# A change to a kernel

A Trainium2 kernel in raw Bass. Each change is traced through the code before it is run; then its result is given, and at the end why.

## The inputs

From the reference program:

~~~python
kernel_name = 'mk_adaln_d1_jaxref_r4_08cac4'
~~~

The reference program's inputs, by name, type and shape:

~~~text
L0_attn_X: float32 [2, 2048, 512]
L0_attn_S_n: float32 [2, 512]
L0_attn_W_Q: float32 [512, 512]
L0_attn_hh_b: float32 [512]
L0_attn_gn_weight: float32 [512]
L0_attn_gn_bias: float32 [512]
L0_ffn_lut: float32 [16]
L0_ffn_gate_idx: int32 [1376, 512]
L0_ffn_up_idx: int32 [1376, 512]
L0_ffn_down_idx: int32 [512, 1376]
L0_c: float32 [2, 512]
L0_wmod: float32 [512, 3072]
~~~

## The kernel

This version passes the check below. Parts that the changes do not touch are left out, as marked.

~~~python
from contextlib import ExitStack, contextmanager
import numpy as np
import concourse.bass as bass
from concourse import mybir
F32 = mybir.dt.float32
F16 = mybir.dt.float16
I32 = mybir.dt.int32
ALU = mybir.AluOpType
ACT = mybir.ActivationFunctionType
AX = mybir.AxisListType.X
RMAX = bass.bass_isa.ReduceOp.max
P = 128
BATCH, T, C = 2, 2048, 512
BLK = 512
A = BLK // P
K = C // P
NB = T // BLK
F = 1376
J = -(-F // P)
F_LAST = F - (J - 1) * P
GRP, GSZ = 32, 16
ROPE = 64
S = 2
# ... lines 24 to 35 left out
class Steps:
# ... lines 37 to 43 left out
    def step(self, ins):
        self.mark(ins)
        self.wait()
# ... lines 47 to 54 left out
def reach(eng, sem, value):
    if not isinstance(value, int) or value > 0:
        eng.wait_ge(sem, value)
def build(nc, x, wq, hh_b, gn_w, gn_b, lut, idx, c_t, wmod, cos, sin, out):
# ... lines 59 to 63 left out
    with ExitStack() as ctx:
        def sb(name, shape, dt):
            return ctx.enter_context(nc.sbuf_tensor(name, shape, dt))
        def sem(name):
            return ctx.enter_context(nc.semaphore(name))
        w_all = sb("w_all", [P, 2 * NCH * BLK], F16)
        W = [w_all[:, h * NCH * BLK:(h + 1) * NCH * BLK] for h in range(2)]
        MOD_AT = (0, 8, NCH, 16, NCH + 16, NCH + 24)
        DIAG_AT = 24
        mod_w = [w_all[:, at * BLK:at * BLK + 2 * K * C].bitcast(F32).rearrange("p (k n) -> p k n", k=K)
                 for at in MOD_AT]
        diag = w_all[:, DIAG_AT * BLK:DIAG_AT * BLK + V * P].rearrange("p (v n) -> p v n", v=V)
        hid = [sb(f"hid{h}", [P, J * S * BLK], F16) for h in range(2)]
        h2 = [sb(f"h2_{h}", [P, S, K, BLK], F16) for h in range(2)]
        work = sb("work", [P, 2 * A * C], F32)
        H = work[:, 0:A * C].rearrange("p (a n) -> p a n", a=A)
        hq_all = work[:, A * C:2 * A * C].bitcast(F16)
        hq = [hq_all[:, h * K * BLK:(h + 1) * K * BLK].rearrange("p (k n) -> p k n", k=K) for h in range(2)]
        R = [sb(f"R{i}", [P, A * C], F32) for i in range(2)]
        xa = sb("xa", [P, A, C], F32)
        h32 = sb("h32", [P, 2, BLK], F32)
        sq = sb("sq", [P, 2, BLK], F32)
        WQ = [sb(f"WQ{h}", [P, K, C], F16) for h in range(2)]
        cosT = sb("cosT", [P, T // P * (ROPE // 2)], F32)
        sinT = sb("sinT", [P, T // P * (ROPE // 2)], F32)
        hhS = sb("hhS", [P, C], F32)
        gaB = sb("gaB", [P, BATCH, C], F32)
        gbB = sb("gbB", [P, BATCH, C], F32)
        sg = sb("sg", [P, S, BLK], F32)
# ... lines 93 to 106 left out
        gs = sb("gs", [P, 4, A * GRP], F32)
        col = sb("col", [P, 16], F32)
        hd = sb("hd", [P, S, BLK], F32)
        ps = ctx.enter_context(nc.psum_tensor("ps", [P, 8 * BLK], F32))
        def bank(i):
            return ps[:, i * BLK:(i + 1) * BLK]
        GU, TB, QY = (0, 1, 2, 3), (4, 5), (6, 7)
        def part(t, i):
            return t[:, i * BLK:(i + 1) * BLK]
        mod_rows = [hd[0:32, 0], hd[0:32, 1], sg[0:32, 0]]
        cT = sg[:, 1, 0:K * 32].rearrange("p (k n) -> p k n", k=K)
        onehot = [hid[i][:, 0:LUT * BLK].rearrange("p (v h n) -> p v h n", v=V, h=2) for i in range(2)]
        idx_sum = [hid[i][:, LUT * BLK:(LUT + 4) * BLK].bitcast(I32).rearrange("p (h n) -> p h n", h=2)
                   for i in range(2)]
        idx16 = [hid[i][:, (LUT + 4) * BLK:(LUT + 6) * BLK].rearrange("p (h n) -> p h n", h=2) for i in range(2)]
# ... lines 122 to 124 left out
        bit = [sq[:, i].bitcast(I32) for i in range(2)]
        mask = [xa[:, i].bitcast(I32) for i in range(3)]
        pairs = [[part(work, g) for g in range(8)], [part(R[g // 4], g % 4) for g in range(8)]]
        (c_wqmax, c_wqall, c_sq, c_isq, c_s, c_is, c_sh, c_kappa, c_kappa2, c_e, c_tmp) = \
# ... lines 129 to 145 left out
        h32_ready = sem("h32_ready"); hi_ready = sem("hi_ready"); lo_ready = sem("lo_ready")
        q_ready = sem("q_ready"); q_taken = sem("q_taken"); pre_tanh = sem("pre_tanh"); tanh_ready = sem("tanh_ready")
        centered = sem("centered"); squared = sem("squared"); sq_summed = sem("sq_summed")
# ... lines 149 to 157 left out
        y_ready = sem("y_ready"); o_ready = sem("o_ready")
# ... lines 159 to 161 left out
        def idx_converted(eng, w):
            if w in POOL_IDX:
                eng.wait_ge(idx16_late, POOL_IDX.index(w) + 1)
            else:
                reach(eng, idx16_ready, w + 1 - (len(POOL_IDX) if w > POOL_IDX[-1] else 0))
# ... lines 167 to 171 left out
        def _(sp):
            def load_x(src, m):
                reach(sp, xt_ready, K * m)
# ... lines 175 to 180 left out
            def load_idx(w, par):
# ... lines 182 to 187 left out
                else:
                    reach(sp, idx_used, w - 1 - SUMMED)
                    sp.dma_start(idx_sel[par], idx[w] if isinstance(w, int) else
                                 idx[bass.ds(w, 1)].squeeze(0)).then_inc(idx_in[par], 16)
# ... lines 192 to 199 left out
            sp.dma_start(hhS[:], hh_b.partition_broadcast(P)).then_inc(const_in, 16)
# ... lines 201 to 212 left out
            sp.dma_start(cosT[:], cos).then_inc(rope_in, 16)
            sp.dma_start(sinT[:], sin).then_inc(rope_in, 16)
# ... lines 215 to 222 left out
            for q in range(NB):
                if 0 < q < NB - 1:
                    load_x(x_toks[0, q + 1], q + 1)
                if q + 1 < NB:
                    reach(sp, x2_out, 16 * q)
                    load_rows((q + 1) % 2, rows_of_block(0, q + 1))
                last = q == NB - 1
                if last:
# ... lines 231 to 235 left out
                for w in range(AHEAD * (q + 1) + (q == 0), AHEAD * (q + 2) - last):
# ... lines 237 to 240 left out
                if not last:
# ... lines 242 to 254 left out
            sp.wait_ge(lo_ready, K * (LN_B[1] + 1))
# ... lines 256 to 264 left out
            def out_rows_of(g, s, first):
                blk = g * S + s
                with sp.Fori(first, first + A // 2) as q:
                    sp.wait_ge(o_ready, blk * A + q + 1)
                    sp.dma_start(out_rows[blk // NB, blk % NB, :, bass.ds(q, 1), :].squeeze(1),
                                 R[R_D[blk] % 2][:, bass.ds(q * C, C)]).then_inc(y_out[R_D[blk] % 2], 16)
# ... lines 271 to 285 left out
            for g in range(G):
# ... lines 287 to 289 left out
                if g == 1:
                    for q in range(NB):
# ... lines 292 to 295 left out
                        if q + 1 < NB:
# ... lines 297 to 299 left out
                            reach(sp, x2_out, 16 * n)
# ... lines 301 to 312 left out
        def _(pool):
# ... lines 314 to 318 left out
            nc.gpsimd.tensor_tensor(esel[:], ident[:, 0:HALF], ident[:, HALF:P], ALU.add).then_inc(esel_ready, 1)
            pool.wait_ge(esel_ready, 1)
            pool.wait_ge(lut_split, 1)
            for h in range(2):
                for v_ in range(V):
                    ins = nc.gpsimd.tensor_scalar(diag[:, v_, h * HALF:(h + 1) * HALF], esel[:],
                                                  lutQ[:, h, v_:v_ + 1], None, ALU.mult)
# ... lines 326 to 328 left out
            def half_idx(w, par):
                reach(pool, onehot_ready, w - 1)
                pool.wait_ge(idx_in[par], (w - par) * 16 + 32)
                nc.gpsimd.tensor_scalar(idx16[par], idx_sum[par], shift[:], None, ALU.add).then_inc(idx16_late, 1)
            def split_lo(m, hi, lo, halves=(0, 1)):
                for k in (2 * h + i for h in halves for i in range(2)):
                    pool.wait_ge(hi_ready, K * m + k + 1)
                    nc.gpsimd.tensor_tensor(lo[:, k], h32[:, k % 2], hi[:, k], ALU.subtract).then_inc(lo_ready, 1)
            def some_pairs(w, par):
                pool.wait_ge(bit_ready, w - SUMMED + 1)
                pool.wait_ge(w_built, w - 1)
                for g in range(POOL_PAIRS):
                    ins = nc.gpsimd.tensor_scalar(pairs[par][g], bit[par], lutD[:, g:g + 1],
                                                  lutS[:, 2 * g:2 * g + 1], ALU.mult, ALU.add)
                ins.then_inc(pool_pairs, 1)
            def table_lo(w, par):
                pool.wait_ge(w_hi, w - SUMMED + 1)
                hi, lo = (W[h][:, bass.ds(w * BLK, BLK)] for h in range(2))
                nc.gpsimd.tensor_tensor(lo, pairs[par][0], hi, ALU.subtract).then_inc(w_built, 1)
            def add_bias_rows(n, b):
# ... lines 349 to 351 left out
                nc.gpsimd.dma_start(R[r][:], bias_dram[b], accum_op=ALU.add).then_inc(rows_added[r], 16)
# ... lines 353 to 366 left out
            for u in range(S * J):
                at = u * BLK
                pool.wait_ge(hid_hi_ready, u + 1)
                nc.gpsimd.tensor_tensor(hid[1][:, at:at + BLK], hd[:, u % S], hid[0][:, at:at + BLK],
                                        ALU.subtract).then_inc(hid_ready, 1)
# ... lines 372 to 387 left out
        def _(act):
            def norm(m, x_=xa):
                ls = ln_sb[:, m % 2]
                act.wait_ge(ln_stats, m + 1)
                for a in range(A):
                    ins = nc.scalar.activation(x_[:, a], x_[:, a], ACT.Identity,
                                               bias=ls[:, 3, a:a + 1], scale=ls[:, 2, a:a + 1])
                ins.then_inc(xn_ready, 1)
            def affine(m, scale, shift, b, dest, dest_free, banks=TB, halves=(0, 1)):
                for k2 in (2 * h for h in halves):
                    for k in (k2, k2 + 1):
                        act.wait_ge(xt_ready, K * m + k + 1)
                        reach(act, lo_ready, K * m + max(k - 1, 0))
                        nc.scalar.activation(h32[:, k % 2], bank(banks[k % len(banks)]), ACT.Identity,
                                             bias=vec[:, shift, k, b:b + 1], scale=vec[:, scale, k, b:b + 1]) \
                          .then_inc(h32_ready, 1)
                    for k in (k2, k2 + 1):
                        act.wait_ge(h32_ready, K * m + k + 1)
# ... lines 406 to 418 stand in the diff
                reach(act, hd_ready, u - 1)
                nc.scalar.activation(sg[:, s], bank(GU[2 * s]), ACT.Silu, scale=c_is).then_inc(silu_ready, 1)
            def silu_last(g, s):
                u = (g * J + J - 1) * S + s
                act.wait_ge(gu_ready, u + 1)
                reach(act, hd_ready, u - 1 + s)
                y = s * HALF
                nc.scalar.activation(sg[HALF:P, s], bank(GU[2 * s])[0:HALF], ACT.Silu, scale=c_is[HALF:P])
                nc.scalar.activation(sg[y + Q4:y + 2 * Q4, 0], bank(GU[1])[y:y + Q4], ACT.Silu,
                                     scale=c_is[y:y + Q4]).then_inc(silu_ready, 1)
            def hid_hi(g, j, s):
                u = (g * J + j) * S + s
                act.wait_ge(hd_ready, u + 1)
                nc.scalar.activation(hid[0][:, bass.ds((j * S + s) * BLK, BLK)], hd[:, s], ACT.Copy) \
                  .then_inc(hid_hi_ready, 1)
            def half_idx(w, par):
                reach(act, onehot_ready, w - 1)
                act.wait_ge(idx_in[par], (w - par) * 16 + 32)
                nc.scalar.activation(idx16[par], idx_sum[par], ACT.Identity, bias=shift[:]).then_inc(idx16_ready, 1)
            def summed_out(w, par):
                act.wait_ge(w_sum, w + 1)
                for half in range(2):
                    rows = slice(half * HALF, (half + 1) * HALF)
                    for h in range(2):
                        ins = nc.scalar.activation(W[h][rows, bass.ds(w * BLK, BLK)],
                                                   bank(GU[2 * par + half])[h * HALF:(h + 1) * HALF], ACT.Copy)
                ins.then_inc(w_built, 1)
            def pair_tables(w, par):
                act.wait_ge(bit_ready, w - SUMMED + 1)
                act.wait_ge(w_built, w - 1)
                for g in range(POOL_PAIRS, 8):
                    ins = nc.scalar.activation(pairs[par][g], bit[par], ACT.Identity,
                                               bias=lutS[:, 2 * g:2 * g + 1], scale=lutD[:, g:g + 1])
# ... lines 452 to 454 left out
            def make_bias(b):
                for k in range(K):
                    ins = nc.scalar.activation(bias_rows[b][:, k * C:(k + 1) * C], gaB[:, b], ACT.Copy,
                                               scale=gnb[:, k:k + 1])
                ins.then_inc(bias_rows_ready, 1)
            def copy_mod(n, sections):
                act.wait_ge(mod_mm, n + 1)
                for i in (s % 3 for s in sections):
                    ins = nc.scalar.activation(mod_rows[i], bank(QY[1])[32 * i:32 * (i + 1)], ACT.Copy)
                ins.then_inc(mod_copied, 1)
            copy_mod(0, (SA, CA))
            norm(0)
            act.wait_ge(lut_split, 1)
            half_idx(0, 0)
            act.wait_ge(vec_ready, 1)
            affine(0, CA, SA, 0, hq[0], lambda: None, halves=(0,))
            copy_mod(1, (GA,))
            affine(0, CA, SA, 0, hq[0], lambda: None, halves=(1,))
            half_idx(1, 1)
            half_idx(2, 0)
            def attn_block(q, last):
# ... lines 476 to 492 stand in the diff
                if not last:
                    affine(q + 1, CA, SA, 0, hq[0], lambda: act.wait_ge(q_ready, A * q + A))
                    half_idx(w + 5, 1)
                else:
                    half_idx(w + 4, 0)
                    copy_mod(2, (SB, CB, GB))
                summed_out(w + 2, 0)
                if not last:
                    summed_out(w + 3, 1)
                    half_idx(w + 6, 0)
            for q in range(NB - 1):
                attn_block(q, False)
            make_bias(1)
            attn_block(NB - 1, True)
            act.wait_ge(bias_out, 16 * BATCH)
            w = AHEAD * NB
            act.wait_ge(x2_out, 16 * NB)
            norm(LN_B[0])
            summed_out(w - 1, 1)
# ... lines 512 to 514 left out
            norm(LN_B[1], xb)
            half_idx(w + 3, 1)
            summed_out(w, 0)
            affine(LN_B[0], CB, SB, 0, h2[0][:, 0], lambda: None, halves=(1,))
            half_idx(w + 4, 0)
            summed_out(w + 1, 1)
            affine(LN_B[1], CB, SB, 0, h2[0][:, 1], lambda: None, halves=(0,))
            half_idx(w + 5, 1)
            summed_out(w + 2, 0)
            affine(LN_B[1], CB, SB, 0, h2[0][:, 1], lambda: None, halves=(1,))
            for i in range(3, 6):
                summed_out(w + i, i % 2)
# ... lines 527 to 542 left out
                    for s in range(S):
                        silu(g, j, s)
                        hid_hi(g, j, s)
            def gate_units_last(g):
                for s in range(S):
                    silu_last(g, s)
                    hid_hi(g, J - 1, s)
            for g in range(G):
                if g == 1:
                    norm(LN_A[NB])
                    gate_units(g, 0, 1)
                    affine(LN_A[NB], CA, SA, 1, hq[0], lambda: None)
                    gate_units(g, 1, 2)
                    def attn_unit_silu(q, i):
                        silu(g, 2 + 2 * q + i // S, i % S)
                    def attn_unit_hi(q, i):
# ... lines 559 to 576 stand in the diff
                    for q in range(NB - 1):
                        attn_block(q, False)
                    attn_block(NB - 1, True)
                    gate_units_last(g)
                if g > 1:
                    gate_units(g, 0, J - 1)
                    gate_units_last(g)
                if g + 1 < G:
                    for s in range(S):
                        blk = (g + 1) * S + s
                        norm(LN_B[blk])
                        affine(LN_B[blk], CB, SB, blk // NB, h2[0][:, s], lambda: None, GU)
        @block.vector
        def _(dve):
            steps = Steps(dve, dstep)
            step = steps.step
# ... lines 593 to 595 left out
            def rsqrt(x_, t_, y_, masks_par=None):
                steps.mark(v.tensor_scalar(y_.bitcast(I32), x_.bitcast(I32), -0.5, RSQRT_SEED, ALU.mult, ALU.add))
                for i in range(9):
# ... lines 599 to 601 left out
                    if i % 3 == 0:
                        ins = v.tensor_tensor(t_, y_, y_, ALU.mult)
                    elif i % 3 == 1:
                        ins = v.scalar_tensor_tensor(t_, t_, -0.5, x_, ALU.mult, ALU.mult)
                    else:
                        ins = v.scalar_tensor_tensor(y_, t_, 1.5, y_, ALU.add, ALU.mult)
                    steps.mark(ins)
                steps.wait()
            def stats(m, x_=xa, masks_par=None):
                if x_ is xa:
                    late = not isinstance(m, int) or m > LN_B[1]
                    dve.wait_ge(x_in, 16 * m + (0 if late else 16))
                else:
                    dve.wait_ge(x_in_h, 16)
                for a in range(A):
                    ins = v.bn_stats(st[:, a], x_[:, a])
                step(ins)
                alone()
                for a in range(A):
                    ins = v.bn_aggr(mv[:, a], st[:, a])
                step(ins)
                ls = ln_sb[:, m % 2]
                reach(dve, xn_ready, m - 1)
                step(v.tensor_scalar(ls[:, 0], mv[:, :, 1], EPS, None, ALU.add))
# ... lines 626 to 662 stand in the diff
                rsqrt(gs[:, 1], gs[:, 2], gs[:, 3], masks_par)
                r = gs[:, 3].rearrange("p (a g) -> p a g", a=A)
                ga = vec[:, GA, :, b].unsqueeze(2).broadcast_to((P, A, GRP))
                step(v.tensor_tensor(r, r, ga, ALU.mult))
                Hg = H.rearrange("p a (g e) -> p (a g) e", e=GSZ)
                v.tensor_tensor(Hg, Hg, gs[:, 3].unsqueeze(2).broadcast_to((P, A * GRP, GSZ)), ALU.mult) \
                 .then_inc(g_ready, 1)
            def residual(n, r, to=()):
                dve.wait_ge(rows_added[r], 16 * (n // 2 + 1))
                for k in range(K):
                    Rk = R[r][:, k * C:(k + 1) * C]
                    dve.wait_ge(gt_ready, K * n + k + 1)
                    v.scalar_tensor_tensor(to[k] if k < len(to) else Rk, bank(TB[k % 2]), gnw[:, k:k + 1], Rk, ALU.mult, ALU.add) \
                     .then_inc(x2_ready, 1)
            def masks(w, par):
# ... lines 678 to 680 left out
            def masks_free(w):
                reach(dve, w_sum, w - 1)
# ... lines 683 to 690 left out
            def build_chunk(w, par, more=True):
# ... lines 692 to 700 left out
                for level, span in ((0, 1), (1, 2), (2, 4)):
                    alone()
                    for at in range(0, 8, 2 * span):
                        ins = v.copy_predicated(g[at], mask[level], g[at + span])
                    step(ins)
                v.tensor_scalar(W[0][:, bass.ds(w * BLK, BLK)], g[0], 1.0, None, ALU.mult).then_inc(w_hi, 1)
            def hidden(g, j, s):
                u = (g * J + j) * S + s
                reach(dve, hid_ready, u - 1)
                dve.wait_ge(silu_ready, u + 1)
                v.scalar_tensor_tensor(hd[:, s], bank(GU[2 * s + 1]), c_kappa, sg[:, s], ALU.mult, ALU.mult) \
                 .then_inc(hd_ready, 1)
            def hidden_last(g, s):
                u = (g * J + J - 1) * S + s
                reach(dve, hid_ready, u - 1)
                dve.wait_ge(silu_ready, u + 1)
                y = s * HALF + Q4
                v.scalar_tensor_tensor(hd[HALF:P, s], bank(GU[2 * s])[HALF:P], c_kappa[HALF:P], sg[HALF:P, s],
                                       ALU.mult, ALU.mult)
                v.scalar_tensor_tensor(hd[Q4:HALF, s], bank(GU[1])[y:y + Q4], c_kappa[y:y + Q4], sg[y:y + Q4, 0],
                                       ALU.mult, ALU.mult).then_inc(hd_ready, 1)
            def hid_lo(g, j, s):
                u = (g * J + j) * S + s
                dve.wait_ge(hid_hi_ready, u + 1)
                at = bass.ds((j * S + s) * BLK, BLK)
                v.tensor_tensor(hid[1][:, at], hd[:, s], hid[0][:, at], ALU.subtract).then_inc(hid_ready, 1)
            def down_out(g, s, q, b, par):
# ... lines 728 to 730 left out
                step(v.scalar_tensor_tensor(hd[:, par], bank(QY[par]), c_kappa2, gbB[:, b], ALU.mult, ALU.mult))
                Rq = R[r][:, bass.ds(q * C, C)]
                v.tensor_tensor(Rq, hd[:, par], Rq, ALU.add).then_inc(o_ready, 1)
            dve.wait_ge(const_in, 80)
            gs2 = gs[:, 2]
            def magnitude(dst, src):
                step(v.tensor_scalar(dst.bitcast(I32), src.bitcast(I32), 0x7FFFFFFF, None, ALU.bitwise_and))
            def exponent(dst, src, lowest, highest):
                step(v.tensor_scalar(dst.bitcast(I32), src.bitcast(I32), 0x7F800000, None, ALU.bitwise_and))
                step(v.tensor_scalar(dst.bitcast(I32), dst.bitcast(I32), lowest * EXP1, highest * EXP1,
                                     ALU.max, ALU.min))
            def field(dst, src, times, plus):
                step(v.tensor_scalar(dst.bitcast(I32), src.bitcast(I32), float(times), plus * EXP1,
                                     ALU.mult, ALU.add))
            tmp16 = gs[:, 0, 0:LUT]
            magnitude(tmp16, lutS[:])
            step(v.tensor_reduce(c_tmp, tmp16, axis=AX, op=ALU.max))
# ... lines 748 to 752 left out
            step(v.tensor_tensor(c_kappa, c_is, c_sh, ALU.mult))
            step(v.tensor_tensor(c_kappa2, c_is, c_tmp, ALU.mult))
            step(v.tensor_scalar(lutS[:], lutS[:], c_s, None, ALU.mult))
            lp = lutS.rearrange("p (g e) -> p e g", e=2)
            v.tensor_tensor(lutD[:], lp[:, 1], lp[:, 0], ALU.subtract)
            step(v.tensor_scalar(lut16[:], lutS[:], 1.0, None, ALU.mult))
            step(v.tensor_scalar(lutH[:, 0], lut16[:], 1.0, None, ALU.mult))
            step(v.tensor_tensor(lutH[:, 1], lutS[:], lutH[:, 0], ALU.subtract))
# ... lines 761 to 766 left out
            stats(0)
            dve.wait_ge(wq_in, 16)
            magnitude(wq_s, wq_f32)
            v.tensor_reduce(c_wqmax, wq_s, axis=AX, op=ALU.max).then_inc(wq_max, 1)
            vps = bank(QY[1])[:, 0:5 * K * BATCH].rearrange("p (s k b) -> p s k b", s=5, k=K)
            dve.wait_ge(vec_mm, 1)
            v.tensor_copy(vec[:, SA], vps[:, SA])
            v.tensor_scalar(vec[:, CA], vps[:, CA], 1.0, None, ALU.add).then_inc(vec_ready, 1)
# ... lines 775 to 777 left out
            field(c_isq, c_sq, -1, 254)
            v.tensor_scalar(hhS[:], hhS[:], c_sq, None, ALU.mult)
            step(v.tensor_scalar(wq_s, wq_f32, c_sq, None, ALU.mult))
            step(v.tensor_scalar(WQ[0].rearrange("p k n -> p (k n)"), wq_s, 1.0, None, ALU.mult))
            v.tensor_tensor(WQ[1].rearrange("p k n -> p (k n)"), wq_s, WQ[0].rearrange("p k n -> p (k n)"),
                            ALU.subtract).then_inc(wq_ready, 1)
            gate_ps = bank(GU[3])[:, 0:5 * K * BATCH].rearrange("p (s k b) -> p s k b", s=5, k=K)
            def gate_of(dst, src, tmp, tmp2):
                v.tensor_scalar(tmp, src, 0.0, 2.0, ALU.is_ge, ALU.mult)
                magnitude(tmp2, src)
                step(v.tensor_scalar(tmp2, tmp2, 0.25, None, ALU.max))
                return v.scalar_tensor_tensor(dst, tmp, 1.0, tmp2, ALU.subtract, ALU.mult)
# ... lines 790 to 792 left out
                m = mod_rows[GA]
                gate_of(m, m, mod_rows[SA], mod_rows[CA]).then_inc(gate_made, 1)
            def gates_of_attn():
                dve.wait_ge(vec_mm, 2)
                v.tensor_copy(vec[:, GA], gate_ps[:, GA])
                for b in range(BATCH):
                    dve.wait_ge(row_mm, b + 1)
                    ins = v.tensor_copy(gaB[:, b], bank(GU[b]))
                ins.then_inc(row_ready, 1)
            masks(0, 0)
            gate_rows(1)
            def scales_of_ffn():
                dve.wait_ge(vec_mm, 3)
                v.tensor_copy(vec[:, SB], vps[:, SB])
                v.tensor_scalar(vec[:, CB], vps[:, CB], 1.0, None, ALU.add).then_inc(vec_ready, 1)
# ... lines 808 to 825 stand in the diff
                else:
                    masks_free(w + 3)
                    group_scale(q, 0, 1)
                    masks(w + 4, 0)
                if last:
                    dve.wait_ge(xt_ready, K * NB)
                    dve.wait_ge(x2_out, 16 * (NB - 1))
                residual(q, half, (xa[:, A - 1], xb[:, A - 1]) if last else ())
            for q in range(NB):
                attn_block(q, q % 2, q == NB - 1)
            w = AHEAD * NB
            dve.wait_ge(x2_ready, K * NB)
            masks_free(w - 1)
            stats(LN_B[0], xa, 1)
            scales_of_ffn()
            gate_rows(2)
            masks_free(w)
            stats(LN_B[1], xb, 0)
            for i in range(1, 6):
                masks(w + i, i % 2)
            for b in range(BATCH):
                dve.wait_ge(row_mm, BATCH + b + 1)
                ins = v.tensor_copy(gbB[:, b], bank(QY[b]))
            step(ins)
# ... lines 850 to 860 left out
            for h in range(2):
                ins = v.memset(W[h][0:P - F_LAST, (NCH - 1) * BLK:], 0.0)
# ... lines 863 to 865 left out
                    for s in range(S):
                        hidden(g, j, s)
                        hid_lo(g, j, s)
            def gate_units_last(g):
                for s in range(S):
                    hidden_last(g, s)
                    hid_lo(g, J - 1, s)
            for g in range(G):
                b = g * S // NB
                if g == 1:
                    stats(LN_A[NB])
                    gate_units(g, 0, 2)
                    def attn_hidden(q, i):
                        hidden(g, 2 + 2 * q + i // S, i % S)
                    def attn_lo(q, i):
# ... lines 881 to 894 stand in the diff
                        residual(n, half)
                        attn_hidden(q, 3); attn_lo(q, 3)
                    for q in range(NB):
                        attn_block(q, q % 2, q == NB - 1)
                    gate_units_last(g)
                if g > 1:
                    gate_units(g, 0, J - 1)
                    gate_units_last(g)
                for s in range(S):
                    blk, nxt = g * S + s, (g + 1) * S + s
                    if g + 1 < G:
                        stats(LN_B[nxt])
                    dve.wait_ge(hid_ready, (g + 1) * J * S)
                    dve.wait_ge(rows_in[R_D[blk] % 2], 16 * (R_D[blk] // 2 + 1))
                    with steps.loop(0, A // 2, 2) as i:
                        for par in range(2):
                            down_out(g, s, 2 * i + par, b, par)
        @block.tensor
        def _(pe):
            def transpose_x(m, a_blocks, x_=xa, banks=TB, halves=(0, 1)):
                pe.wait_ge(xn_ready, m + 1)
                for k in (2 * h + i for h in halves for i in range(2)):
                    if k == 0:
                        reach(pe, h32_ready, K * m)
                        reach(pe, x2_ready, K * a_blocks)
                    if k >= len(banks):
                        pe.wait_ge(h32_ready, K * m + k - 1)
                    for a in range(A):
# ... lines 923 to 933 stand in the diff
                                                   start=(k == 0 and i == 0), stop=(k == K - 1 and i == 2))
                    ins.then_inc(q_ready, 1)
            def transpose_g(n, m):
                pe.wait_ge(g_ready, n + 1)
                pe.wait_ge(h32_ready, K * (m + 1))
                for k in range(K):
                    if k >= 2:
                        pe.wait_ge(x2_ready, K * n + k - 1)
                    for a in range(A):
                        ins = nc.tensor.transpose(bank(TB[k % 2])[:, a * P:(a + 1) * P],
                                                  H[:, a, k * P:(k + 1) * P], ident[:])
                    ins.then_inc(gt_ready, 1)
            def sum_chunk(w, par, first=False):
                pe.wait_ge(onehot_ready, w + 1)
                reach(pe, w_built, w if first else w - 1)
                for half in range(2):
                    for v_ in range(V):
                        ins = nc.tensor.matmul(bank(GU[2 * par + half]), diag[:, v_], onehot[par][:, v_, half],
                                               start=v_ == 0, stop=v_ == V - 1)
                ins.then_inc(w_sum, 1)
            def gate_up(g, j, s):
                u = (g * J + j) * S + s
                reach(pe, hd_ready, u - 1)
                for t in range(2):
                    for k in range(K):
                        for i, (wp, hp) in enumerate(SPLIT):
                            at = (2 * j + t) * BLK + k * P
                            ins = nc.tensor.matmul(bank(GU[2 * s + t]), W[wp][:, bass.ds(at, P)], h2[hp][:, s, k],
                                                   start=(k == 0 and i == 0), stop=(k == K - 1 and i == 2))
                ins.then_inc(gu_ready, 1)
            def gate_up_last(g):
                X, Y = (2 * J - 2) * BLK, (2 * J - 1) * BLK
                for s in range(S):
                    u = (g * J + J - 1) * S + s
                    reach(pe, hd_ready, u - 1)
                    for k in range(K):
                        for i, (wp, hp) in enumerate(SPLIT):
                            ins = nc.tensor.matmul(bank(GU[2 * s]), W[wp][:, X + k * P:X + (k + 1) * P],
                                                   h2[hp][:, s, k], start=(k == 0 and i == 0),
                                                   stop=(k == K - 1 and i == 2))
                    if s == 0:
                        for k in range(K):
                            for i, (wp, hp) in enumerate(SPLIT):
                                for y in range(S):
                                    ins = nc.tensor.matmul(bank(GU[1])[y * HALF:(y + 1) * HALF],
# ... lines 979 to 982 left out
            def down(g, s, q, par, first=False):
                d = (g * S + s) * A + q
                reach(pe, o_ready, d - 1 if g or s or par else d)
                for j in range(J):
                    if first and j == J - 1:
                        pe.wait_ge(hid_ready, (g + 1) * J * S - S + s + 1)
                    for i, (wp, hp) in enumerate(SPLIT):
                        at = (j * S + s) * BLK + q * P
                        w_at = (2 * J + j) * BLK
                        ins = nc.tensor.matmul(bank(QY[par]), hid[hp][:, bass.ds(at, P)], W[wp][:, w_at:w_at + BLK],
                                               start=(j == 0 and i == 0), stop=(j == J - 1 and i == 2))
                ins.then_inc(y_ready, 1)
            def mod_product(sections):
                for s in sections:
                    i = s % 3
                    pe.wait_ge(mod_in[s], 16)
                    for k in range(K):
                        ins = nc.tensor.matmul(bank(QY[1])[32 * i:32 * (i + 1)],
# ... lines 1001 to 1003 left out
            def mod_vec(n, sections, to=QY[1]):
                pe.wait_ge(mod_copied, n + 1)
                for s in sections:
                    for kb in range(K):
                        at = (s * K + kb) * BATCH
                        ins = nc.tensor.transpose(bank(to)[:, at:at + BATCH],
# ... lines 1010 to 1012 left out
            def mod_row(s, banks):
                pe.wait_ge(gate_made, s // 3 + 1)
                for b in range(BATCH):
                    nc.tensor.matmul(bank(banks[b]), ident[0:BATCH, b:b + 1].broadcast_to((BATCH, P)),
                                     mod_rows[s % 3][0:BATCH], start=True, stop=True) \
                      .then_inc(row_mm, 1)
            pe.wait_ge(silu_c, 1)
            pe.wait_ge(id_ready, 1)
            mod_product((SA, CA))
            mod_vec(0, (SA, CA))
            pe.wait_ge(vec_ready, 1)
            transpose_x(0, 0, halves=(0,))
            mod_product((GA,))
            transpose_x(0, 0, halves=(1,))
            pe.wait_ge(wq_ready, 1)
            pe.wait_ge(diag_ready, 1)
# ... lines 1029 to 1041 stand in the diff
                    mod_product((SB, CB, GB))
                    transpose_g(q, q)
                else:
                    transpose_x(q + 1, q)
                sum_chunk(w + 2, 0)
                if last:
                    mod_vec(2, (SB, CB))
                if not last:
                    sum_chunk(w + 3, 1)
                    transpose_g(q, q + 1)
            attn_block(0, gates=True)
            with pe.Fori(1, NB - 1) as q:
                attn_block(q)
            attn_block(NB - 1, last=True)
            w = AHEAD * NB
            sum_chunk(w - 1, 1)
# ... lines 1058 to 1065 left out
            mod_row(GB, QY)
# ... lines 1067 to 1069 left out
            for g in range(G):
                if g == 0:
                    for s in range(S):
                        pe.wait_ge(lo_ready, K * (LN_B[s] + 1))
                        gate_up(g, 0, s)
                    with pe.Fori(1, J - 1) as j:
                        pe.wait_ge(w_built, 2 * j + 2)
                        for s in range(S):
                            gate_up(g, j, s)
                    pe.wait_ge(w_built, 2 * J)
                    gate_up_last(g)
                    pe.wait_ge(w_built, NCH + 1)
                else:
                    pe.wait_ge(lo_ready, K * (LN_B[S * g + 1] + 1))
                if g == 1:
                    gate_up(g, 0, 0)
                    gate_up(g, 0, 1)
                    gate_up(g, 1, 0)
                    transpose_x(LN_A[NB], NB)
# ... lines 1089 to 1096 stand in the diff
                        gate_up(g, 3 + 2 * q, 0)
                        gate_up(g, 3 + 2 * q, 1)
                        transpose_g(n, m if last else m + 1)
                    with pe.Fori(0, NB - 1) as q:
                        attn_block(q, False)
                    attn_block(NB - 1, True)
                    gate_up_last(g)
                if g > 1:
                    with pe.Fori(0, J - 1) as j:
                        for s in range(S):
                            gate_up(g, j, s)
                    gate_up_last(g)
                pe.wait_ge(hid_ready, (g + 1) * J * S - S)
                for s in range(S):
                    down(g, s, 0, 0, True)
# ... lines 1112 to 1118 left out
def chunks(gate_idx, up_idx, down_idx):
    full, half = (J - 1) * P, (J - 1) * P + HALF
    both = lambda first, end: [gate_idx[first:end], up_idx[first:end]]
    rows = [part for j in range(J - 1) for part in both(j * P, (j + 1) * P)]
    rows += both(full, half) + both(half, F) + [np.zeros((HALF, C), gate_idx.dtype)]
    gate_up = np.concatenate(rows).reshape(2 * J, P, K, P).transpose(0, 3, 2, 1).reshape(2 * J, P, BLK)
    down_t = np.ascontiguousarray(down_idx.T)
    pad = np.zeros((J * P - F, C), down_t.dtype)
    down = np.concatenate([down_t[:full], pad, down_t[half:], down_t[full:half]]).reshape(J, P, K * P)
    return np.concatenate([gate_up, down])
def rope_tables():
    e = (np.arange(0, ROPE, 2, dtype=np.float32) / np.float32(ROPE)).astype(np.float64)
    inv_freq = (1 / (np.float64(10000) ** e).astype(np.float32)).astype(np.float32)
    angle = np.arange(T, dtype=np.float32)[:, None] * inv_freq[None, :]
    lay = lambda a: np.ascontiguousarray(
        a.astype(np.float32).reshape(T // P, P, ROPE // 2).transpose(1, 0, 2).reshape(P, -1))
    return lay(np.cos(angle.astype(np.float64))), lay(np.sin(angle.astype(np.float64)))
def kernel(**inputs):
# ... lines 1137 to 1145 left out
    aps = {k: nc.dram_tensor(f"{k}_dram", v.shape, mybir.dt.from_np(v.dtype), kind="ExternalInput").ap()
# ... lines 1147 to 1151 left out
~~~

## The check

Each version is built for the chip and then run in the instruction-level simulator with its race detector on. The run must end, and the outputs must be finite and agree with the reference within bounds. A version can fail by a data race, a semaphore race, a deadlock, NaN or inf, wrong values, a read of memory that it has not written, or a refusal by the build. The simulator fills memory that was never written with NaN and refuses most reads of bytes that still belong to an earlier tile.

## Change 1, to the kernel above

~~~diff
--- before.py
+++ after.py
@@ -406,13 +406,15 @@
                         if k == 0:
                             dest_free()
                         nc.scalar.activation(dest[:, k], h32[:, k % 2], ACT.Copy).then_inc(hi_ready, 1)
-            def tanh(n, a):
-                act.wait_ge(pre_tanh, A * n + a + 1)
-                nc.scalar.activation(H[:, a], H[:, a], ACT.Tanh, scale=c_isq).then_inc(tanh_ready, 1)
-            def square(n, a):
-                act.wait_ge(centered, A * n + a + 1)
-                reach(act, sq_summed, A * n + max(a - 1, 0))
-                nc.scalar.activation(sq[:, a % 2], H[:, a], ACT.Square).then_inc(squared, 1)
+            def tanh(n, pair):
+                a = 2 * pair
+                act.wait_ge(pre_tanh, A * n + a + 2)
+                nc.scalar.activation(H[:, a:a + 2], H[:, a:a + 2], ACT.Tanh, scale=c_isq).then_inc(tanh_ready, 2)
+            def square(n, pair):
+                a = 2 * pair
+                act.wait_ge(centered, A * n + a + 2)
+                reach(act, sq_summed, A * n + a)
+                nc.scalar.activation(sq[:], H[:, a:a + 2], ACT.Square).then_inc(squared, 2)
             def silu(g, j, s):
                 u = (g * J + j) * S + s
                 act.wait_ge(gu_ready, u + 1)
@@ -476,17 +478,18 @@
                 w = AHEAD * q
                 tanh(q, 0)
                 half_idx(w + 3, 1)
-                tanh(q, 1); square(q, 0); tanh(q, 2); square(q, 1)
+                if q:
+                    if not last:
+                        norm(q + 1)
+                    summed_out(w, 0)
+                tanh(q, 1)
+                square(q, 0)
                 if q == 0:
-                    tanh(q, 3)
                     act.wait_ge(row_ready, 1)
                     make_bias(0)
-                if not last:
                     norm(q + 1)
-                if q:
-                    tanh(q, 3)
-                summed_out(w, 0)
-                square(q, 2); square(q, 3)
+                    summed_out(w, 0)
+                square(q, 1)
                 if not last:
                     half_idx(w + 4, 0)
                 summed_out(w + 1, 1)
@@ -559,18 +562,18 @@
                         hid_hi(g, 2 + 2 * q + i // S, i % S)
                     def attn_block(q, last):
                         n, m = NB + q, LN_A[NB] + q
-                        tanh(n, 0); tanh(n, 1); square(n, 0); tanh(n, 2); square(n, 1)
+                        tanh(n, 0)
                         if not last:
                             norm(m + 1)
-                        tanh(n, 3)
                         attn_unit_silu(q, 0)
-                        square(n, 2)
+                        tanh(n, 1)
+                        square(n, 0)
                         attn_unit_silu(q, 1)
                         for h in range(2):
                             if not last:
                                 affine(m + 1, CA, SA, 1, hq[0], lambda: act.wait_ge(q_ready, A * n + A), halves=(h,))
                             if h == 0:
-                                square(n, 3)
+                                square(n, 1)
                         attn_unit_hi(q, 0); attn_unit_hi(q, 1)
                         for i in range(2, 2 * S):
                             attn_unit_silu(q, i); attn_unit_hi(q, i)
@@ -626,37 +629,41 @@
                 rsqrt(ls[:, 0], ls[:, 1], ls[:, 2], masks_par)
                 v.scalar_tensor_tensor(ls[:, 3], mv[:, :, 0], -1.0, ls[:, 2], ALU.mult, ALU.mult) \
                  .then_inc(ln_stats, 1)
-            def rope_relu(n, q, a):
+            def rope_relu(n, q, pair):
+                a, half = 2 * pair, ROPE // 2
                 reach(dve, pre_tanh, A * n + a)
-                dve.wait_ge(q_ready, A * n + a + 1)
-                Q = bank(QY[a % 2])
-                half = ROPE // 2
+                reach(dve, sq_summed, A * n)
+                dve.wait_ge(q_ready, A * n + a + 2)
+                Q = ps[:, QY[0] * BLK:(QY[0] + 2) * BLK].rearrange("p (a n) -> p a n", a=2)
                 at = (q * A + a) * half
-                cs, sn = cosT[:, bass.ds(at, half)], sinT[:, bass.ds(at, half)]
-                Qr = Q[:, 0:ROPE].rearrange("p (i e) -> p e i", e=2)
-                rot2 = gs2[:, 0:ROPE].rearrange("p (i e) -> p e i", e=2)
-                tmp2 = gs2[:, ROPE:2 * ROPE].rearrange("p (i e) -> p e i", e=2)
-                both = lambda t: t.unsqueeze(1).broadcast_to((P, 2, half))
-                v.tensor_tensor(rot2, Qr, both(cs), ALU.mult)
-                step(v.tensor_tensor(tmp2, Qr, both(sn), ALU.mult))
-                v.tensor_tensor(rot2[:, 0], rot2[:, 0], tmp2[:, 1], ALU.subtract)
-                step(v.tensor_tensor(rot2[:, 1], rot2[:, 1], tmp2[:, 0], ALU.add))
-                v.scalar_tensor_tensor(H[:, a, ROPE:], Q[:, ROPE:], 0.0, hhS[:, ROPE:], ALU.max, ALU.add) \
-                 .then_inc(q_taken, 1)
-                v.scalar_tensor_tensor(H[:, a, 0:ROPE], gs2[:, 0:ROPE], 0.0, hhS[:, 0:ROPE],
-                                       ALU.max, ALU.add).then_inc(pre_tanh, 1)
-            def center(n, a):
-                dve.wait_ge(tanh_ready, A * n + a + 1)
-                Hg = H[:, a].rearrange("p (g e) -> p g e", e=GSZ)
-                sums = gs[:, 0, a * GRP:(a + 1) * GRP]
+                table = lambda t: t[:, at:at + 2 * half].rearrange("p (a i) -> p a i", a=2)
+                rot, tmp = (gs[:, i].rearrange("p (a i e) -> p e a i", a=2, e=2) for i in (2, 3))
+                for e in range(2):
+                    Qe = Q[:, :, 0:ROPE].rearrange("p a (i e) -> p e a i", e=2)[:, e]
+                    v.tensor_tensor(rot[:, e], Qe, table(cosT), ALU.mult)
+                    ins = v.tensor_tensor(tmp[:, e], Qe, table(sinT), ALU.mult)
+                step(ins)
+                v.tensor_tensor(rot[:, 0], rot[:, 0], tmp[:, 1], ALU.subtract)
+                step(v.tensor_tensor(rot[:, 1], rot[:, 1], tmp[:, 0], ALU.add))
+                over = lambda t: t.unsqueeze(1).broadcast_to((P, 2, t.shape[1]))
+                v.scalar_tensor_tensor(H[:, a:a + 2, ROPE:], Q[:, :, ROPE:], 0.0, over(hhS[:, ROPE:]),
+                                       ALU.max, ALU.add).then_inc(q_taken, 2)
+                v.scalar_tensor_tensor(H[:, a:a + 2, 0:ROPE], gs[:, 2].rearrange("p (a n) -> p a n", a=2), 0.0,
+                                       over(hhS[:, 0:ROPE]), ALU.max, ALU.add).then_inc(pre_tanh, 2)
+            def center(n, pair):
+                a = 2 * pair
+                dve.wait_ge(tanh_ready, A * n + a + 2)
+                Hg = H[:, a:a + 2].rearrange("p a (g e) -> p (a g) e", e=GSZ)
+                sums = gs[:, 0, a * GRP:(a + 2) * GRP]
                 step(v.tensor_reduce(sums, Hg, axis=AX, op=ALU.add))
-                v.scalar_tensor_tensor(Hg, sums.unsqueeze(2).broadcast_to((P, GRP, GSZ)), -1.0 / GSZ, Hg,
+                v.scalar_tensor_tensor(Hg, sums.unsqueeze(2).broadcast_to((P, 2 * GRP, GSZ)), -1.0 / GSZ, Hg,
                                        ALU.mult, ALU.add) \
-                 .then_inc(centered, 1)
-            def sum_squares(n, a):
-                dve.wait_ge(squared, A * n + a + 1)
-                v.tensor_reduce(gs[:, 1, a * GRP:(a + 1) * GRP], sq[:, a % 2].rearrange("p (g e) -> p g e", e=GSZ),
-                                axis=AX, op=ALU.add).then_inc(sq_summed, 1)
+                 .then_inc(centered, 2)
+            def sum_squares(n, pair):
+                a = 2 * pair
+                dve.wait_ge(squared, A * n + a + 2)
+                v.tensor_reduce(gs[:, 1, a * GRP:(a + 2) * GRP], sq.rearrange("p a (g e) -> p (a g) e", e=GSZ),
+                                axis=AX, op=ALU.add).then_inc(sq_summed, 2)
             def group_scale(n, b, masks_par=None):
                 dve.wait_ge(sq_summed, A * n + A)
                 step(v.tensor_scalar(gs[:, 1], gs[:, 1], 1.0 / GSZ, EPS, ALU.mult, ALU.add))
@@ -808,18 +815,19 @@
             def attn_block(q, half, last):
                 w = AHEAD * q
                 masks(w + 1, 1)
-                rope_relu(q, q, 0); rope_relu(q, q, 1); center(q, 0); rope_relu(q, q, 2); center(q, 1)
+                rope_relu(q, q, 0)
+                if q and not last:
+                    stats(q + 1)
+                center(q, 0)
+                rope_relu(q, q, 1)
+                sum_squares(q, 0)
                 if q == 0:
-                    rope_relu(q, q, 3)
                     gates_of_attn()
-                if not last:
                     stats(q + 1)
-                if q:
-                    rope_relu(q, q, 3)
-                sum_squares(q, 0); center(q, 2); sum_squares(q, 1); center(q, 3)
+                center(q, 1)
                 if not last:
                     masks(w + 2, 0)
-                sum_squares(q, 2); sum_squares(q, 3)
+                sum_squares(q, 1)
                 if last:
                     group_scale(q, 0)
                     masks(w + 2, 0)
@@ -881,14 +889,16 @@
                         hid_lo(g, 2 + 2 * q + i // S, i % S)
                     def attn_block(q, half, last):
                         n, m = NB + q, LN_A[NB] + q
-                        rope_relu(n, q, 0); rope_relu(n, q, 1); center(n, 0); rope_relu(n, q, 2); center(n, 1)
+                        rope_relu(n, q, 0)
                         if not last:
                             stats(m + 1)
-                        rope_relu(n, q, 3)
-                        sum_squares(n, 0); center(n, 2); sum_squares(n, 1); center(n, 3)
+                        center(n, 0)
                         attn_hidden(q, 0)
-                        sum_squares(n, 2); sum_squares(n, 3)
+                        rope_relu(n, q, 1)
+                        sum_squares(n, 0)
+                        center(n, 1)
                         attn_hidden(q, 1)
+                        sum_squares(n, 1)
                         group_scale(n, 1)
                         attn_lo(q, 0); attn_lo(q, 1)
                         attn_hidden(q, 2); attn_lo(q, 2)
@@ -923,11 +933,12 @@
                         ins = nc.tensor.transpose(bank(banks[k % len(banks)])[:, a * P:(a + 1) * P],
                                                   x_[:, a, k * P:(k + 1) * P], ident[:])
                     ins.then_inc(xt_ready, 1)
-            def project(n, m, y_before):
-                pe.wait_ge(lo_ready, K * (m + 1))
-                reach(pe, o_ready, y_before)
-                for a in range(A):
-                    reach(pe, q_taken, A * n + max(a - 1, 0))
+            def project(n, m, y_before, pair):
+                if pair == 0:
+                    pe.wait_ge(lo_ready, K * (m + 1))
+                    reach(pe, o_ready, y_before)
+                reach(pe, q_taken, A * n + 2 * pair)
+                for a in (2 * pair, 2 * pair + 1):
                     for k in range(K):
                         for i, (wp, hp) in enumerate(SPLIT):
                             ins = nc.tensor.matmul(bank(QY[a % 2]), hq[hp][:, k, a * P:(a + 1) * P], WQ[wp][:, k],
@@ -1029,13 +1040,16 @@
             pe.wait_ge(mod_copied, 2)
             def attn_block(q, last=False, gates=False):
                 w = AHEAD * q
-                project(q, q, 0)
+                project(q, q, 0, 0)
                 if gates:
+                    project(q, q, 0, 1)
                     pe.wait_ge(gate_made, 1)
                     mod_vec(1, (GA,), GU[3])
                     mod_row(GA, GU)
                     pe.wait_ge(row_ready, 1)
                 sum_chunk(w, 0, True)
+                if not gates:
+                    project(q, q, 0, 1)
                 sum_chunk(w + 1, 1)
                 if last:
                     pe.wait_ge(q_taken, A * NB)
@@ -1089,8 +1103,9 @@
                     gate_up(g, 1, 1)
                     def attn_block(q, last):
                         n, m = NB + q, LN_A[NB] + q
-                        project(n, m, A * S * g)
+                        project(n, m, A * S * g, 0)
                         gate_up(g, 2 + 2 * q, 0)
+                        project(n, m, A * S * g, 1)
                         gate_up(g, 2 + 2 * q, 1)
                         if not last:
                             transpose_x(m + 1, n)
~~~

### Trace

1. Hunks in diff order.
 - ACT `tanh`/`square`: one instruction per pair of token blocks on `H[:, a:a+2]` and all of `sq`; `tanh_ready` and `squared` rise by 2.
 - ACT first-batch `attn_block`: `norm(q + 1)` and `summed_out(w, 0)` move, with q = 0 apart.
 - ACT second-batch `attn_block`: `tanh`, `square` and `norm` are reordered around the silu units.
 - DVE `rope_relu`, `center`, `sum_squares`: paired; both QY banks (6, 7) read at once; scratch now `gs[:, 2]` and `gs[:, 3]`; `q_taken`, `pre_tanh`, `centered`, `sq_summed` rise by 2.
 - DVE block bodies, both batches: reordered; `stats` moves earlier.
 - PE `project`: split by `pair`; waits on `q_taken` change.
 - PE block bodies: `sum_chunk(w, 0, True)` or `gate_up(..., 0)` goes between the two projects.

2. Shapes of the rope. `Q = ps[:, 3072:4096]` viewed [P, 2, 512]. `Qe` is [P, 2, 32], steps 512 and 2. `rot[:, e]` comes from 128 columns split as a=2, i=32, e=2, giving [P, 2, 32]. `table` is `t[:, at:at + 64]` viewed [P, 2, 32]; the largest `at` is (3*4+2)*32 = 448, and 448+64 = 512 is the table's exact width. On DVE `q` comes from `range(NB)`, so the slice is by plain integers. The values hold: `rot[:,0]` = Q0·cos − Q1·sin and `rot[:,1]` = Q1·cos + Q0·sin, as in the removed code. The relu outputs are [P, 2, 448] and [P, 2, 64], and `over` broadcasts `hhS` to the same shapes.

3. Is one DVE instruction across two PSUM banks legal? The Trainium skill's advanced-details page states that TRN2 allows reading multiple PSUM banks with a single instruction. Each of these instructions has only one PSUM tensor input, the others being SBUF. All SBUF inputs start at partition 0, so the quadrant hazard is absent.

4. QY hand-over. Pair 0 of block n: PE waits `reach(pe, q_taken, A * n + 2 * pair)`, which is 4n, then writes banks 6 and 7, giving `q_ready` 4n+2. DVE waits `A * n + a + 2` = 4n+2, so neither bank is being written while it reads. `q_taken` becomes 4n+2 on the relu instruction, after the rope reads were waited for by `step(ins)`. PE pair 1 waits 4n+2, writes both banks, and DVE waits 4n+4. For n = 0 the first wait is zero and skipped; bank 7's earlier readers are covered by `pe.wait_ge(mod_copied, 2)` and `pe.wait_ge(vec_ready, 1)`. The last block's `pe.wait_ge(q_taken, A * NB)` is 16, reached by eight increments of 2. No bank conflict here.

5. New scratch `gs[:, 3]`: the previous block's last `group_scale` instruction reads `gs[:, 3]` and only increments `g_ready`, with no step. Can the next `rope_relu` overwrite it early? Between them comes `residual`, with `dve.wait_ge(gt_ready, K * n + k + 1)`; PE raises `gt_ready` only after `pe.wait_ge(g_ready, n + 1)`. So that read has finished. Inside a block, pair 1 rewrites `gs[:, 2]`, read last by pair 0's `pre_tanh` instruction; `reach(dve, pre_tanh, A * n + a)` = 4n+2 orders it. The subtract that reads `tmp[:, 1]` is unmarked, but the marked add follows it and the DVE queue is strict FIFO by the skill's PSUM page; the pre_tanh instruction is later again.

6. `H`, `sums`, `sq`. Tanh on pair a waits `pre_tanh` 4n+a+2, center waits `tanh_ready` 4n+a+2, Square waits `centered` 4n+a+2. `sq` is now whole per pair: Square pair 1 waits `sq_summed` 4n+2, so the pair 0 sum has read it; pair 0 of the next block waits 4n+4. Sums occupy `gs[:, 0, 0:64]` then 64:128; `gs[:, 1]` likewise, so `group_scale` after `sq_summed` 4n+4 sees all 128 columns. Rewriting `H` in the next block comes after all K `gt_ready` waits in `residual`.

7. Trip q = 0 by hand. PE: project pairs 0 and 1, then gates, `row_ready`, sum_chunk(0). DVE: rope 0, center 0, rope 1, sum_squares 0, gates, stats(1), center 1, masks(2), sum_squares 1. ACT: tanh 0, half_idx(3), tanh 1, square 0, wait `row_ready`, bias, norm(1), summed_out(0), square 1. `squared` 2 needs only tanh 1 and center 0, both before the gates; `row_ready` then frees ACT and PE. `square(1)` needs `centered` 4, which needs `tanh_ready` 4, already given. summed_out(0) needs PE's sum_chunk(0), freed by `row_ready`. It drains.

8. Middle trip q = 1, w = 4. ACT: tanh 0, half_idx(7), norm(2), summed_out(4), tanh 1. Could norm(2) before tanh 1 close a cycle? DVE runs stats(2) right after rope 0, before `center`. It needs x block 2, whose `load_x` waits on `xt_ready` for earlier transposes. The details in the SP lines are partly left out, but nothing printed there waits on block 1's tanh. summed_out(4) needs sum_chunk(4), which sits before project pair 1 and needs `w_built` 4, raised by the previous block's summed_out(3). Then project pair 1 needs `q_taken` 6 from rope 0, and rope 1 gets `q_ready` 8. No cycle.
 Last trip q = 3: no norm or stats; summed_out(12) needs sum_chunk(12), onehot 12 having been made by masks(12) in block 2. The rest is as in q = 1.

9. Second batch. PE: project 0, gate_up(s=0), project 1, gate_up(s=1), transpose_x. ACT: tanh 0, norm, silu 0, tanh 1, square 0, silu 1, affine half 0, square 1, affine half 1. DVE: rope 0, stats, center 0, hidden 0, rope 1, sum 0, center 1, hidden 1, sum 1.
 With u0 the block's first unit, gate_up(s=0) needs `hd_ready` u0−1 and gate_up(s=1) needs u0; both are met by the prior block, which finishes hidden 3. hidden 0 needs silu 0, which follows only tanh 0 and norm. sum 0 needs square 0, after tanh 1, after rope 1. hidden 1 needs silu 1, after square 0. sum 1 needs square 1, after affine half 0, whose transposes follow gate_up(s=1) and norm, and whose `dest_free` needs `q_ready` 4n+4, given by project 1. The hid_hi calls come later, ahead of hid_lo on DVE after group_scale. It drains.
 `hq` is overwritten only after that `q_ready` wait, so the split projects keep their operands.

10. `then_inc(..., 2)` on a compute instruction: the Trainium skill's overview lists compute semaphores as incremented by 1. Is 2 refused? The hardware constraint is worded "must" for the DMA count of 16, and the same list gives compute "by 1". Nothing printed in the builder decides it. All waits are at-least waits whose thresholds are multiples of 2 with one incrementing engine per semaphore, so the arithmetic is sound. This stays the residual doubt.

11. Remaining legality: ACT Tanh and Square on [P, 2, 512] SBUF; `sq.rearrange` and `Hg` merge contiguous dimensions; the PE `Fori` passes a register into `reach`, which accepts non-integers. All fit.

12. Forecast: no race, cycle or wrong index was found. The riskiest new access is the write to `gs[:, 3]`, closed by the `gt_ready` waits in `residual`; next is the move of `norm` before tanh 1, closed by `stats` following only rope 0. The remaining doubt is the increment of 2 and the left-out SP lines. A pass is expected.

Verdict before the run: it passes the check (chance of passing: 83 in 100).

### Result

The version passed the check.

## Why change 1 passed

A near version deadlocked:

~~~text
DeadlockException: Deadlock detected!
simulate(): machine quiescent with 18 timeline(s) still parked — deadlock:
  Core 0: ACT waits for DVE, DVE waits for ACT.
  The program has branches, so an instruction said to be still to come may never run.
  Core 0: ACT is stuck at I-1583 (EventSemaphore, just before kernel.py:412): pre_tanh (Sem142) is 18 and must be >= 20. DVE I-3421 (TensorScalarPtr, kernel.py:651) woul
~~~

From that version to this one:

~~~diff
--- before.py
+++ after.py
@@ -566,6 +566,6 @@
                         if not last:
                             norm(m + 1)
+                        attn_unit_silu(q, 0)
                         tanh(n, 1)
-                        attn_unit_silu(q, 0)
                         square(n, 0)
                         attn_unit_silu(q, 1)
~~~

The place that the near version broke is the second batch's `attn_block`, where ACT and DVE feed each other in program order. DVE runs `rope_relu(n, q, 0)`, `center(n, 0)`, `attn_hidden(q, 0)` and only then `rope_relu(n, q, 1)`. So `tanh(n, 1)` on ACT depends on a DVE instruction that stands behind `attn_hidden(q, 0)`, and that one waits for `silu_ready`. ACT issues `attn_unit_silu(q, 0)` before `tanh(n, 1)`, so the hidden unit is freed first, `rope_relu` for pair 1 follows, and the tanh wait is met.

The near version put `tanh(n, 1)` ahead of `attn_unit_silu(q, 0)`. For q = 0, n = 4, and pair 1 has a = 2, so the wait is 4*4 + 2 + 2 = 20. Pair 0 brings `pre_tanh` to 18. The message shows exactly that on ACT: "pre_tanh (Sem142) is 18 and must be >= 20", with DVE and ACT waiting on each other. DVE's parked instruction is cut off in the message; it is likely the one after `dve.wait_ge(silu_ready, u + 1)` in `hidden`. The rule comes from the code: waits block an in-order queue, and each queue held the other's signal behind its own wait. The pass shows that this order drains in the simulator; a chip run is not run.

The trace in hindsight. The forecast was right, and step 9 decided it: it lists ACT's "silu 0, tanh 1" against DVE's "hidden 0, rope 1" and sees that hidden 0 is freed first. Step 12 ranks `gs[:, 3]` and the norm move above it; the near run shows that the silu order was the fragile spot.

Step 9, "which follows only tanh 0 and norm": `silu` also waits `gu_ready` u+1, raised by `gate_up(g, 2 + 2 * q, 0)`, and `hd_ready`; both are met without tanh 1.

Step 8, "The rest is as in q = 1": the last trip skips `affine`, and runs `half_idx(w + 4, 0)` later with `copy_mod(2, (SB, CB, GB))`.

The result settles step 10's doubt for build and simulator: the increment of 2 was accepted. The SP lines left out caused no failure.

To carry over. When work on two in-order engines is interleaved, check for each wait that the instruction that raises its semaphore does not stand behind a wait on something this engine issues later. Here, a silu unit had to come before the tanh whose input DVE makes after that unit's hidden product.
